# A change to a kernel

A Trainium2 kernel in Tile for eight cores. Each change is traced through the code before it is run; then its result is given, and at the end why.

## The inputs

From the reference program:

~~~python
kernel_name = 'mk_macaron_d1_jaxref_r8_d9d753'
~~~

The reference program's inputs, by name, type and shape, before any split over the cores:

~~~text
L0_attn_x: bfloat16 [32, 256, 128]
L0_attn_Wq: bfloat16 [128, 128]
L0_attn_Wk: bfloat16 [128, 128]
L0_attn_Wv: bfloat16 [128, 128]
L0_attn_Wo: bfloat16 [128, 128]
L0_attn_bo: bfloat16 [128]
L0_ffn_ln1_g: bfloat16 [128]
L0_ffn_ln1_b: bfloat16 [128]
L0_ffn_Wqkv: bfloat16 [128, 384]
L0_ffn_Wproj: bfloat16 [128, 128]
L0_ffn_ln2_g: bfloat16 [128]
L0_ffn_ln2_b: bfloat16 [128]
L0_ffn_Wgate: bfloat16 [128, 8]
L0_ffn_W1: bfloat16 [8, 128, 512]
L0_ffn_b1: bfloat16 [8, 512]
L0_ffn_W2: bfloat16 [8, 512, 128]
L0_ffn_b2: bfloat16 [8, 128]
~~~

## The kernel

This version passes the check below.

~~~python
import math
import ml_dtypes
import numpy as np
import concourse.bass as bass
from concourse import mybir
from concourse.kernels.custom_comms.mesh import tile_mesh_allgather_device
dt = mybir.dt
AF = mybir.ActivationFunctionType
ALU = mybir.AluOpType
AX = mybir.AxisListType
F32, F16, BF16 = dt.float32, dt.float16, dt.bfloat16
GROUP = [list(range(8))]
EPS = 1e-5
CAPACITY = 2048.0
def input_shard_spec():
    return {"L0_attn_x": (("core_a", "core_b", "hbm"), None, None)}
def _f32_consts():
    p = np.arange(128)
    f = (p % 64) // 8 % 4
    inv = (1.0 / 10000.0 ** (np.arange(0, 8, 2, dtype=np.float32) / np.float32(8.0))).astype(np.float32)
    ang = np.arange(256, dtype=np.float32)[None, :] * inv[f][:, None]
    cos, sin = np.cos(ang), np.sin(ang)
    sc = np.float32(1.0 / math.sqrt(8.0))
    expw = np.tile(8.0 - np.arange(8, dtype=np.float32), (128, 1))
    return np.concatenate([cos * sc, sin * sc, cos, sin, expw], axis=1).astype(np.float32)
def _bf16_consts():
    p = np.arange(128)
    ident = np.eye(128)
    tri = (p[:, None] <= p[None, :]).astype(np.float64)
    ones = np.ones((128, 128))
    return np.concatenate([ident, tri, ones], axis=1).astype(ml_dtypes.bfloat16)
BIG = 60000.0
def _f16_consts():
    sel = np.zeros((128, 4, 2, 64))
    for hp in range(2):
        sel[48 + hp, :, hp, :] = 1.0
    r = np.arange(64)
    sel[64:, :, :] = BIG * np.eye(64)[:, None, None, :]
    tq = np.zeros((128, 64))
    tk = np.zeros((128, 64))
    tq[64:] = -BIG * (r[None, :] < r[:, None])
    tk[64:] = -BIG * (r[None, :] > r[:, None])
    return np.concatenate([sel.reshape(128, 512), tq, tk], axis=1).astype(np.float16)
def kernel(tc, ins, outs):
    nc = tc.nc
    V, S, G, T = nc.vector, nc.scalar, nc.gpsimd, nc.tensor
    out = outs[0]
    PS = bass.MemoryType.PSUM
    cf_d = nc.inline_tensor(_f32_consts(), name="cf32")
    cb_d = nc.inline_tensor(_bf16_consts(), name="cbf16")
    rk_d = nc.inline_tensor(
        np.repeat((np.arange(8)[None, :] < np.arange(8)[:, None]).astype(np.float32), 8, axis=1), name="rkmask"
    )
    ch_d = nc.inline_tensor(_f16_consts(), name="cf16")
    with (
        tc.manual_schedule(engines={mybir.EngineType.PE, mybir.EngineType.Activation, mybir.EngineType.DVE}),
        tc.tile_pool(name="const", bufs=1) as cp,
        tc.tile_pool(name="state", bufs=1) as sp,
        tc.tile_pool(name="work", bufs=2) as wp,
        tc.tile_pool(name="small", bufs=3) as mp,
        tc.tile_pool(name="psm", bufs=2, space=PS) as psm,
        tc.tile_pool(name="pst", bufs=3, space=PS) as pst,
        tc.tile_pool(name="psx", bufs=2, space=PS) as psx,
        tc.tile_pool(name="pso", bufs=1, space=PS) as pso,
    ):
        cb = cp.tile([128, 128 * 3], BF16, name="cb")
        nc.scalar.dma_start(out=cb[:], in_=cb_d[:, :])
        xin = [cp.tile([128, 4, 128], BF16, name=f"xin{j}") for j in range(2)]
        xd = ins["L0_attn_x"][:, :, :].rearrange("b (q p) d -> p (b q) d", p=128)
        nc.sync.dma_start(out=xin[0][:], in_=xd[:, 0:4, :])
        rows = cp.tile([36, 128], BF16, name="rows")
        for i, k in enumerate(["L0_ffn_ln1_g", "L0_ffn_ln1_b", "L0_ffn_ln2_g", "L0_ffn_ln2_b"]):
            nc.sync.dma_start(out=rows[32 + i : 33 + i, :], in_=ins[k][:].rearrange("(o d) -> o d", o=1))
        nc.sync.dma_start(out=rows[0:32, :], in_=ins["L0_ffn_b1"][:, :].rearrange("e (c f) -> (e c) f", f=128))
        wqkv = cp.tile([128, 384], BF16, name="wqkv")
        nc.scalar.dma_start(out=wqkv[:], in_=ins["L0_ffn_Wqkv"][:, :])
        ch = cp.tile([128, 640], F16, name="ch")
        nc.scalar.dma_start(out=ch[:], in_=ch_d[:, :])
        cf = cp.tile([128, 1024 + 8], F32, name="cf")
        nc.scalar.dma_start(out=cf[:], in_=cf_d[:, :])
        nc.sync.dma_start(out=xin[1][:], in_=xd[:, 4:8, :])
        wproj = cp.tile([128, 128], BF16, name="wproj")
        nc.sync.dma_start(out=wproj[:], in_=ins["L0_ffn_Wproj"][:, :])
        wg = cp.tile([128, 8], BF16, name="wg")
        nc.sync.dma_start(out=wg[:], in_=ins["L0_ffn_Wgate"][:, :])
        bo = cp.tile([1, 128], BF16, name="bo")
        wa = cp.tile([128, 4, 128], BF16, name="wa")
        b2 = cp.tile([32, 4, 128], BF16, name="b2")
        rkm = cp.tile([128, 64], F32, name="rkm")
        w1 = cp.tile([128, 8, 512], BF16, name="w1")
        w2 = cp.tile([128, 8, 4, 128], BF16, name="w2")
        def load_rest():
            for e in range(0, 8, 2):
                nc.sync.dma_start(
                    out=w1[:, e : e + 2, :], in_=ins["L0_ffn_W1"][e : e + 2, :, :].rearrange("e d f -> d e f")
                )
                nc.sync.dma_start(
                    out=w2[:, e : e + 2, :, :],
                    in_=ins["L0_ffn_W2"][e : e + 2, :, :].rearrange("e (c f) d -> f e c d", f=128),
                )
                yield
            G.memset(b2[:], 0.0)
            for t in range(4):
                nc.sync.dma_start(out=b2[8 * t : 8 * t + 8, t, :], in_=ins["L0_ffn_b2"][:, :])
            yield
            pid = nc.sync.partition_id()
            nc.sync.dma_start(out=rkm[:], in_=rk_d[bass.ds(pid, 1), :].to_broadcast([128, 64]))
            yield
            for i, k in enumerate(["L0_attn_Wq", "L0_attn_Wk", "L0_attn_Wv", "L0_attn_Wo"]):
                nc.sync.dma_start(out=wa[:, i, :], in_=ins[k][:, :])
            nc.sync.dma_start(out=bo[:], in_=ins["L0_attn_bo"][:].rearrange("(o d) -> o d", o=1))
            yield
            for j in range(2):
                for hp in range(2):
                    G.tensor_copy(
                        perm(wap[:, j, :])[:, hp, :, :],
                        wa[:, j, :].rearrange("p (c h i) -> p h i c", h=2, i=8)[:, hp, :, :],
                    )
        tabs = (cf[:, 0:512], cf[:, 512:1024])
        expw = cf[:, 1024:1032]
        idb = cb[:, 0:128]
        trib = cb[:, 128:256]
        oneb = cb[:, 256:384]
        qd = [cp.tile([128, 2, 8, 256], F16, name=f"qd{j}") for j in range(3)]
        kz = [cp.tile([128, 8, 4, 2, 64], F16, name=f"kz{j}") for j in range(3)]
        kd = [cp.tile([128, 2, 8, 256], F16, name=f"kd{j}") for j in range(3)]
        qz = [cp.tile([128, 8, 4, 2, 64], F16, name=f"qz{j}") for j in range(3)]
        zsel = ch[:, 0:512].rearrange("p (o c) -> p o c", o=1).to_broadcast([128, 8, 512])
        def clear_copy(d):
            G.memset(d[:, 1, :, :].rearrange("p a t -> p (a t)").bitcast(F32), 0.0)
        def set_mask(eng, d, c0):
            m = ch[:, c0 : c0 + 64].rearrange("p (o c) -> p o c", o=1).to_broadcast([128, 32, 64])
            eng(d[:, 0, :, :].rearrange("p a (b t) -> p (a b) t", t=64), m)
        def set_select(eng, d):
            eng(d[:].rearrange("p a b h t -> p (a b h t)").rearrange("p (u c) -> p u c", c=512), zsel)
        nhalf = cp.tile([128, 8], F32, name="nhalf")
        V.memset(nhalf[:], -0.5)
        euler = cp.tile([128, 32], F32, name="euler")
        V.memset(euler[:], math.e)
        for d in (kd[0], kd[1]):
            clear_copy(d)
        id16 = cp.tile([128, 128], F16, name="id16")
        V.tensor_copy(id16[:], idb)
        id32 = cp.tile([128, 128], F32, name="id32")
        V.tensor_copy(id32[:], idb)
        scr = [nc.dram_tensor(f"scr{i}", [2, 2, 3, 8, 8, 256], F16) for i in range(12)]
        mscr = [nc.dram_tensor(f"mscr{i}", [2, 8, 4, 64], F16) for i in range(12)]
        vz = [cp.tile([128, 2, 4, 8, 18], F16, name=f"vz{j}") for j in range(2)]
        prob = [cp.tile([128, 6 * 512], F16, name=f"prob{i}") for i in range(2)]
        cols = cp.tile([128, 36], F32, name="cols")
        b1c = cols[:, 0:32].rearrange("p (e c) -> p e c", e=8)
        g1c, be1c, g2c, be2c = (cols[:, 32 + i : 33 + i] for i in range(4))
        perm = lambda a: a.rearrange("p (h i c) -> p h i c", h=2, i=8)
        wqr = cp.tile([128, 4, 128], BF16, name="wqr")
        wvf = cp.tile([128, 128], BF16, name="wvf")
        wap = cp.tile([128, 2, 128], BF16, name="wap")
        wv5 = wqkv[:].rearrange("p (c h s i) -> p s h i c", h=2, s=3, i=8)
        def prepare():
            set_mask(V.tensor_copy, kd[0], 576)
            yield
            prow = psm.tile([128, 36], BF16, tag="m", name="prow")
            T.transpose(prow[:], rows[:], idb[0:36, 0:36])
            V.tensor_copy(cols[:], prow[:])
            yield
            for j in (1, 0):
                r = perm(wqr[:, 2 * j + 1, :])
                for hp in range(2):
                    V.tensor_copy(perm(wqr[:, 2 * j, :])[:, hp, :, :], wv5[:, j, hp, :, :])
                    V.tensor_scalar(
                        out=r[:, hp, 0:4, :], in0=wv5[:, j, hp, 4:8, :], scalar1=-1.0, scalar2=None, op0=ALU.mult
                    )
                    V.tensor_copy(r[:, hp, 4:8, :], wv5[:, j, hp, 0:4, :])
            yield
            set_select(V.tensor_copy, qz[0])
            yield
            V.tensor_copy(
                wvf[:].rearrange("p (h i) -> p h i", i=8),
                wqkv[:].rearrange("p (h s i) -> p h s i", s=3, i=8)[:, :, 2, :],
            )
            for j in range(2):
                G.memset(vz[j][:].rearrange("p a b c d -> p (a b c d)").bitcast(F32), 0.0)
                for hp in range(2):
                    G.memset(vz[j][64 * hp : 64 * hp + 64, :, :, :, 9 * hp + 8 : 9 * hp + 9], 1.0)
            yield
            clear_copy(qd[0])
            set_mask(V.tensor_copy, qd[0], 512)
            yield
            set_select(V.tensor_copy, kz[0])
            yield
            set_mask(V.tensor_copy, kd[1], 576)
            yield
            set_select(V.tensor_copy, qz[1])
            clear_copy(qd[1])
            yield
            set_mask(V.tensor_copy, qd[1], 512)
            yield
            set_select(S.copy, kz[1])
            clear_copy(kd[2])
            yield
            set_mask(G.tensor_copy, kd[2], 576)
            set_select(S.copy, qz[2])
            yield
            clear_copy(qd[2])
            set_mask(G.tensor_copy, qd[2], 512)
            set_select(S.copy, kz[2])
            for t_ in prob:
                G.memset(t_[:, 2048:3072].bitcast(F32), 0.0)
            yield
        x = [sp.tile([128, 4, 128], F32, name=f"x{j}") for j in range(2)]
        xn = [sp.tile([128, 4, 128], F32, name=f"xn{j}") for j in range(2)]
        h2 = [sp.tile([128, 512], F16, name=f"h2_{j}") for j in range(2)]
        h2lo = [sp.tile([128, 512], F16, name=f"h2lo_{j}") for j in range(2)]
        saved = sp.tile([128, 8, 4, 128], F16, name="saved")
        clock, pending, beside = [0], [], []
        def later(n, fn):
            pending.append((clock[0] + n, fn))
        def slot():
            clock[0] += 1
            due = [e_ for e_ in pending if e_[0] <= clock[0]]
            for e_ in due:
                pending.remove(e_)
            for e_ in due:
                e_[1]()
            for g_ in list(beside):
                if next(g_, beside) is beside:
                    beside.remove(g_)
        def run(main):
            for _ in main:
                slot()
        def drain():
            while pending or beside:
                slot()
        def chain(*gens):
            for g_ in gens:
                yield from g_
        order = mybir.DependencyInfo(mybir.DependencyClass.NoSync, mybir.DependencyReason.DATA)
        def act(kind, *args, **kw):
            S.activation(*args, **kw)
        def stats(src, double):
            st = mp.tile([128, 2, 6], F32, tag="bst", name="bst")
            mv = mp.tile([128, 2, 2], F32, tag="mv", name="mv")
            for t in range(2):
                V.bn_stats(st[:, t, :], src[:, t, :])
                V.bn_aggr(mv[:, t, :], st[:, t, :])
            ve = mp.tile([128, 2, 2], F32, tag="ve", name="ve")
            V.tensor_scalar(out=ve[:, 0, :], in0=mv[:, :, 1], scalar1=EPS, scalar2=None, op0=ALU.add)
            if double:
                V.tensor_scalar(
                    out=ve[:, 1, :], in0=mv[:, :, 1], scalar1=1.0 + EPS, scalar2=EPS * EPS, op0=ALU.mult, op1=ALU.add
                )
            n = 2 if double else 1
            r = mp.tile([128, 2, 2], F32, tag="r", name="r")
            G.tensor_tensor(
                out=r[:, 0:n, :], in0=ve[:, 0:n, :], in1=nhalf[:, 0 : 2 * n].rearrange("p (a t) -> p a t", t=2), op=ALU.pow
            )
            return mv, r
        def normalize(dst, src, mv, r):
            nm = mp.tile([128, 2], F32, tag="nmr", name="nmr")
            V.scalar_tensor_tensor(out=nm[:], in0=mv[:, :, 0], scalar=-1.0, in1=r, op0=ALU.mult, op1=ALU.mult)
            for t in range(2):
                S.activation(dst[:, t, :], src[:, t, :], AF.Identity, bias=nm[:, t : t + 1], scale=r[:, t : t + 1])
        def turned(src):
            p = psm.tile([128, 256], F32, tag="m", name="ptr")
            for t in range(2):
                T.transpose(p[:, 128 * t : 128 * t + 128], src[:, t, :], id32[:])
            return p
        def affine(p, gcol, bcol):
            d32 = wp.tile([128, 256], F32, tag="d32", name="d32")
            if gcol is not None:
                S.activation(d32[:], p[:], AF.Identity, bias=bcol, scale=gcol)
            else:
                S.copy(d32[:], p[:])
            return d32
        def split(hi, lo, d32):
            V.tensor_copy(hi, d32[:])
            G.tensor_tensor(out=lo, in0=d32[:], in1=hi, op=ALU.subtract)
        LOAD, TURN = 13, 8
        SC = 1.0 / math.sqrt(8.0)
        flat = lambda a: a.rearrange("p (o f) -> p o f", o=1)
        max_done, score_done = {-3, -2, -1}, {-3, -2, -1}
        def front(A, b, fast=False):
            ly, rope = A["ly"], A["rope"]
            idx = 4 * ly + b
            j, bb = divmod(b, 2)
            while not A["ready"][b]:
                yield
            src = A["src"][j][:, 2 * bb : 2 * bb + 2, :]
            mv, r = stats(src, rope)
            yield
            yield
            xh = wp.tile([128, 2, 128], F32, tag="xh", name="xh")
            normalize(xh, src, mv, r[:, 1 if rope else 0, :])
            if rope:
                for t in range(2):
                    G.tensor_scalar(
                        out=xn[j][:, 2 * bb + t, :], in0=src[:, t, :], scalar1=mv[:, t, 0:1], scalar2=r[:, 0, t : t + 1],
                        op0=ALU.subtract, op1=ALU.mult,
                    )
            yield
            p = turned(xh)
            yield
            d32 = affine(p, g1c if rope else None, be1c)
            yield
            h16 = wp.tile([128, 256], F16, tag="h16", name="h16")
            hlo = wp.tile([128, 256], F16, tag="hlo", name="hlo")
            split(h16[:], hlo[:], d32)
            hdup = wp.tile([128, 4, 2, 64], F16, tag="hdup", name="hdup")
            G.tensor_copy(hdup[:], h16[:].rearrange("p (b o k) -> p b o k", b=4, o=1).to_broadcast([128, 4, 2, 64]))
            yield
            yield
            hl = wp.tile([128, 2, 3, 256], F16, tag="hl", name="hl")
            sd = scr[idx]
            def store(w):
                (V if fast else G).tensor_copy(hl[:, w, 2 if w else 1, :], hl[:, w, 0, :])
                for hp in range(2):
                    nc.sync.dma_start(
                        out=sd[w, hp, :, :, :, :].rearrange("s i c t -> (i c) s t"), in_=hl[64 * hp : 64 * hp + 64, w, :, :]
                    )
            if rope:
                for w in (1, 0):
                    p = psm.tile([128, 2, 256], F32, tag="m", name="pq")
                    for i in range(2):
                        T.matmul(p[:, i, :], wqr[:, 2 * w + i, :], h16[:], start=i == 0, stop=False)
                    for i in range(2):
                        T.matmul(p[:, i, :], wqr[:, 2 * w + i, :], hlo[:], start=False, stop=i == 1)
                    yield
                    t1 = wp.tile([128, 2, 256], F32, tag="t1", name="t1")
                    t3 = wp.tile([128, 256], F32, tag="t3", name="t3")
                    V.tensor_tensor(out=t1[:], in0=p[:], in1=tabs[w].rearrange("p (a t) -> p a t", a=2), op=ALU.mult)
                    (V if fast else G).tensor_tensor(out=t3[:], in0=t1[:, 0, :], in1=t1[:, 1, :], op=ALU.add)
                    if not fast:
                        yield
                    V.tensor_copy(hl[:, w, 0, :], t3[:])
                    (V if fast else G).tensor_tensor(
                        out=hl[:, w, 1 if w else 2, :], in0=t3[:], in1=hl[:, w, 0, :], op=ALU.subtract
                    )
                    store(w)
            else:
                p = psm.tile([128, 2, 256], F32, tag="m", name="pq")
                for i in range(2):
                    T.matmul(p[:, i, :], wap[:, i, :], h16[:], start=i == 0, stop=False)
                for i in range(2):
                    T.matmul(p[:, i, :], wap[:, i, :], hlo[:], start=False, stop=i == 1)
                yield
                for w in (1, 0):
                    f = 1.0 if w else SC
                    S.mul(hl[:, w, 0, :], p[:, w, :], f)
                    V.scalar_tensor_tensor(
                        out=hl[:, w, 1 if w else 2, :], in0=p[:, w, :], scalar=f, in1=hl[:, w, 0, :],
                        op0=ALU.mult, op1=ALU.subtract,
                    )
                    store(w)
            A["stored"].add(b)
            yield
            pv = psm.tile([128, 4, 128], F32, tag="m", name="pv")
            for kb in range(4):
                T.matmul(
                    pv[:, kb, :], hdup[:, kb, :, :].rearrange("p o k -> p (o k)"), wvf[:] if rope else wa[:, 2, :],
                    start=kb == 0, stop=kb == 3,
                )
            yield
            for hp in range(2):
                ps = slice(64 * hp, 64 * hp + 64)
                S.copy(
                    vz[j][ps, bb, :, :, 9 * hp : 9 * hp + 8],
                    pv[ps, :, :].rearrange("p k (c h i) -> p k c h i", h=2, i=8)[:, :, :, hp, :],
                )
        def load_maxima(A, b):
            idx = 4 * A["ly"] + b
            while b not in A["stored"] or idx - 3 not in max_done:
                yield
            n, sd = idx % 3, scr[idx]
            for hp in range(2):
                nc.sync.dma_start(
                    out=kd[n][8 * hp : 8 * hp + 8, :, :, :].rearrange("p c a t -> p c (a t)"),
                    in_=flat(sd[1, hp, 0, :, :, :].rearrange("i c t -> i (c t)")).to_broadcast([8, 2, 2048]),
                )
                nc.sync.dma_start(
                    out=qz[n][8 * hp : 8 * hp + 8, :, :, hp, :],
                    in_=sd[0, hp, 0, :, :, :].rearrange("i c (b t) -> i c b t", b=4),
                )
            A["loaded"][b] = clock[0]
        def load_scores(A, b):
            idx = 4 * A["ly"] + b
            while b not in A["loaded"] or idx - 3 not in score_done:
                yield
            n, sd = idx % 3, scr[idx]
            nc.sync.dma_start(
                out=qd[n][0:48, :, :, :].rearrange("p c a t -> p c (a t)"),
                in_=flat(sd[0, :, :, :, :, :].rearrange("h s i c t -> (h s i) (c t)")).to_broadcast([48, 2, 2048]),
            )
            for hp in range(2):
                nc.sync.dma_start(
                    out=kz[n][24 * hp : 24 * hp + 24, :, :, hp, :],
                    in_=sd[1, hp, :, :, :, :].rearrange("s i c (b t) -> (s i) c b t", b=4),
                )
            A["front"][b] = clock[0]
        def since(A, key, b, n):
            return b in A[key] and clock[0] >= A[key][b] + n
        def maxima(A, b):
            while not since(A, "loaded", b, LOAD) or 4 * A["ly"] + b - 3 not in score_done:
                yield
            for n in range(10):
                max_bank(A, b, n)
                yield
        raws = {}
        def max_bank(A, b, n):
            ly = A["ly"]
            m_ = (4 * ly + b) % 3
            gg, p = divmod(n, 5)
            if n == 0:
                raws[b] = mp.tile([128, 2, 5, 8], F32, tag="raw", name="raw")
            raw = raws[b]
            mx = psx.tile([128, 512], F32, tag="mx", name="mx")
            jobs = [(p, 3, 0), (p, 2, 256), (p, 0, 448)] if p < 4 else [(c, 1, 128 * c) for c in range(4)]
            for x_, (c, i, o) in enumerate(jobs):
                c += 4 * gg
                lw = qz[m_][:, c, i, :, :].rearrange("p h t -> p (h t)")
                if i:
                    T.matmul(
                        mx[:, o : o + 64 * i], lw, kd[m_][:, 1, c, 0 : 64 * i], start=x_ == 0, stop=False
                    )
                t0 = 64 * i
                T.matmul(
                    mx[:, o + 64 * i : o + 64 * i + 64], lw, kd[m_][:, 0, c, t0 : t0 + 64],
                    start=False, stop=x_ == len(jobs) - 1,
                )
            V.tensor_reduce(
                out=raw[:, gg, p, :], in_=mx[:].rearrange("p (s k) -> p s k", k=64), axis=AX.X, op=ALU.max, negate=True
            )
            if n == 9:
                nm = mp.tile([128, 2, 4, 4], F16, tag="nm", name="nm")
                G.tensor_copy(nm[:, :, :, 0], raw[:, :, 0:4, 7])
                V.tensor_reduce(out=nm[:, :, :, 3], in_=raw[:, :, 0:4, 0:4], axis=AX.X, op=ALU.min)
                V.tensor_reduce(out=nm[:, :, :, 2], in_=raw[:, :, 0:4, 4:7], axis=AX.X, op=ALU.min)
                V.tensor_reduce(
                    out=nm[:, :, :, 1], in_=raw[:, :, 4, :].rearrange("p g (c s) -> p g c s", s=2), axis=AX.X, op=ALU.min
                )
                ms = mscr[4 * ly + b]
                def turn():
                    pn = psm.tile([32, 128], F16, tag="m", name="pn")
                    T.transpose(pn[:], nm[:].rearrange("p g c i -> p (g c i)"), id16[:])
                    nmT = mp.tile([32, 128], F16, tag="nmT", name="nmT")
                    S.copy(nmT[:], pn[:])
                    nc.sync.dma_start(
                        out=ms[:, :, :, :].rearrange("h c i q -> (c i) h q"), in_=nmT[:].rearrange("p (h q) -> p h q", h=2)
                    )
                    nc.sync.dma_start(
                        out=qd[m_][48:50, :, :, :].rearrange("p c a t -> p c (a t)"),
                        in_=flat(ms[:, :, :, :].rearrange("h c i q -> h (c i q)")).to_broadcast([2, 2, 2048]),
                    )
                    A["maxed"][b] = clock[0]
                    max_done.add(4 * ly + b)
                later(1, turn)
        def score_bank(A, b, gg, p, pr):
            m_ = (4 * A["ly"] + b) % 3
            st = pst.tile([128, 512], F32, tag="st", name="st")
            if p < 4:
                jobs = [(p, 0, 0, 1, 0), (p, 0, 1, 3, 64), (p, 1, 2, 2, 256), (p, 2, 2, 1, 384), (p, 2, 3, 1, 448)]
            else:
                jobs = [(c, kb, kb, 1, 128 * c + 32 * (kb - 1)) for c in range(4) for kb in (1, 3)]
            for x_, (c, kb, qb, n, o) in enumerate(jobs):
                c += 4 * gg
                t0 = 64 * qb
                T.matmul(
                    st[:, o : o + 64 * n], kz[m_][:, c, kb, :, :].rearrange("p h t -> p (h t)"),
                    qd[m_][:, 0 if kb == qb else 1, c, t0 : t0 + 64 * n], start=x_ == 0, stop=x_ == len(jobs) - 1,
                )
            if p < 4:
                act("exp", pr[:, 512 * p : 512 * p + 512], st[:], AF.Exp)
            else:
                zp = pr[:, 2048:3072].rearrange("p (s z q) -> p s z q", z=2, q=64)
                act("exp", zp[:, :, 1, :], st[:].rearrange("p (s q) -> p s q", q=64), AF.Exp)
        def pv_pair(b, gg, p, pr, po):
            j, bb = divmod(b, 2)
            c = 4 * gg + p
            o, z = 512 * p, 2048 + 256 * p
            first = c == 0
            for qt, kb, o_ in (
                (0, 0, o), (0, 1, z), (1, 0, o + 128), (1, 1, o + 256), (1, 2, o + 384), (1, 3, z + 128),
            ):
                T.matmul(
                    po[:, qt, c, :], pr[:, o_ : o_ + 128], vz[j][:, bb, kb, c, :], start=first, stop=c == 7 and kb == 3,
                )
                first = False
        def weigh(b, po, wo, bias, emit):
            po4 = po[:].rearrange("p a c (h i) -> p a (c h) i", h=2)
            rl = mp.tile([128, 2, 16, 1], F32, tag="rl", name="rl")
            V.reciprocal(rl[:], po4[:, :, :, 8:9])
            on = wp.tile([128, 2, 16, 8], F16, tag="on", name="on")
            V.tensor_tensor(out=on[:], in0=po4[:, :, :, 0:8], in1=rl[:].to_broadcast([128, 2, 16, 8]), op=ALU.mult)
            def turn():
                pt = psm.tile([128, 256], F16, tag="m", name="pt")
                for qb in range(2):
                    T.transpose(pt[:, 128 * qb : 128 * qb + 128], on[:, qb, :, :].rearrange("p h i -> p (h i)"), id16[:])
                oT = wp.tile([128, 256], F16, tag="oT", name="oT")
                S.copy(oT[:], pt[:])
                def out_():
                    py = psm.tile([128, 2, 128], F32, tag="m", name="py")
                    for qb in range(2):
                        T.matmul(py[:, qb, :], oT[:, 128 * qb : 128 * qb + 128], wo, start=qb == 0, stop=qb == 1 and bias is None)
                    if bias is not None:
                        T.matmul(
                            py[:], oneb[0:1, :], bias.rearrange("p (o d) -> p o d", o=1).to_broadcast([1, 2, 128]),
                            start=False, stop=True,
                        )
                    emit(b, py)
                later(2, out_)
            later(2, turn)
        def scores(A, seqs, prev=None):
            po = A.get("po")
            for u in range(2 * seqs[0], 2 * seqs[-1] + 2):
                b, gg = divmod(u, 2)
                while not since(A, "front", b, LOAD) or not since(A, "maxed", b, TURN):
                    yield
                pr = prob[u % 2]
                for p in range(5):
                    score_bank(A, b, gg, p, pr)
                    if gg == 1 and p == 4:
                        score_done.add(4 * A["ly"] + b)
                    weigh_step(A, p)
                    yield
                A["prev"] = (b, gg, pr)
        def scores_end(A):
            for p in range(4):
                weigh_step(A, p)
                yield
        def weigh_step(A, p):
            if A.get("prev") is None or p == 4:
                return
            b, gg, pr = A["prev"]
            if gg == 0 and p == 0:
                A["po"] = pso.tile([128, 2, 8, 18], F32, tag="po", name="po")
            pv_pair(b, gg, p, pr, A["po"])
            if p == 3:
                A["prev"] = None
                if gg == 1:
                    weigh(b, A["po"], A["wo"], A["bias"], A["emit"])
        def tl(tag, dtype=F32):
            return mp.tile([128, 4, 8], dtype, tag=tag, name=tag)
        bc = lambda a: a.rearrange("p (t o) -> p t o", o=1).to_broadcast([128, 4, 8])
        ew = expw.rearrange("p (o e) -> p o e", o=1).to_broadcast([128, 4, 8])
        def onehot(src, mxv, tag):
            w = tl(tag + "w")
            V.tensor_tensor(out=w[:], in0=src, in1=bc(mxv), op=ALU.is_equal)
            V.tensor_tensor(out=w[:], in0=w[:], in1=ew, op=ALU.mult)
            wm = mp.tile([128, 4], F32, tag=tag + "m", name=tag + "m")
            V.tensor_reduce(out=wm[:], in_=w[:], axis=AX.X, op=ALU.max)
            oh = tl(tag + "o")
            V.tensor_tensor(out=oh[:], in0=w[:], in1=bc(wm[:]), op=ALU.is_equal)
            return oh
        def route(j, pg, chosen, done):
            lg = tl("lg")
            V.tensor_copy(lg[:], pg[:])
            mx1 = mp.tile([128, 4], F32, tag="mx1", name="mx1")
            V.tensor_reduce(out=mx1[:], in_=lg[:], axis=AX.X, op=ALU.max)
            ex = tl("ex")
            V.tensor_tensor(out=ex[:], in0=lg[:], in1=bc(mx1[:]), op=ALU.subtract)
            ee = tl("ee")
            if j == 0:
                S.activation(ee[:], ex[:], AF.Exp)
            oh1 = onehot(lg[:], mx1[:], "o1")
            l2 = tl("l2")
            V.scalar_tensor_tensor(out=l2[:], in0=oh1[:], scalar=-3e38, in1=lg[:], op0=ALU.mult, op1=ALU.add)
            mx2 = mp.tile([128, 4], F32, tag="mx2", name="mx2")
            V.tensor_reduce(out=mx2[:], in_=l2[:], axis=AX.X, op=ALU.max)
            oh2 = onehot(l2[:], mx2[:], "o2")
            mkb = mp.tile([128, 4, 8], BF16, tag=f"mkb{j}", name="mkb")
            V.tensor_tensor(out=mkb[:], in0=oh1[:], in1=oh2[:], op=ALU.add)
            chosen(mkb)
            def gates():
                sm = mp.tile([128, 4], F32, tag="sm", name="sm")
                V.tensor_reduce(out=sm[:], in_=ee[:], axis=AX.X, op=ALU.add)
                rs_ = mp.tile([128, 4], F32, tag="rs_", name="rs_")
                V.reciprocal(rs_[:], sm[:])
                ge = mp.tile([128, 4, 8], F32, tag=f"ge{j}", name="ge")
                V.tensor_tensor(out=ge[:], in0=ee[:], in1=bc(rs_[:]), op=ALU.mult)
                V.tensor_tensor(out=ge[:], in0=ge[:], in1=mkb[:], op=ALU.mult)
                done(ge)
            def power():
                G.tensor_tensor(out=ee[:], in0=euler[:].rearrange("p (t e) -> p t e", t=4), in1=ex[:], op=ALU.pow)
                later(11, gates)
            later(*((3, power) if j else (1, gates)))
        def ffn(ly, finish, ready, src):
            A = {
                "ly": ly, "rope": True, "wo": wproj[:], "bias": None, "ready": ready, "src": src,
                "stored": set(), "loaded": {}, "front": {}, "maxed": {},
            }
            ge, mkb, kept = {}, {}, {}
            def emit(b, py):
                j, bb = divmod(b, 2)
                xs = xn[j][:, 2 * bb : 2 * bb + 2, :]
                cs = slice(256 * bb, 256 * bb + 256)
                V.tensor_tensor(out=xs, in0=xs, in1=py[:], op=ALU.add)
                mv, r = stats(xs, False)
                box = {}
                def s1():
                    box["xh"] = wp.tile([128, 2, 128], F32, tag="xh", name="xh")
                    normalize(box["xh"], xs, mv, r[:, 0, :])
                def s2():
                    box["p"] = turned(box["xh"])
                def s3():
                    box["d"] = affine(box["p"], g2c, be2c)
                def s4():
                    split(h2[j][:, cs], h2lo[j][:, cs], box["d"])
                    if bb == 1:
                        A["h2"].add(j)
                def s5():
                    pg = psm.tile([128, 4, 8], F32, tag="m", name="pg")
                    for t in range(4):
                        ts_ = slice(128 * t, 128 * t + 128)
                        T.matmul(pg[:, t, :], h2[j][:, ts_], wg[:], start=t == 0, stop=False)
                    for t in range(4):
                        ts_ = slice(128 * t, 128 * t + 128)
                        T.matmul(pg[:, t, :], h2lo[j][:, ts_], wg[:], start=False, stop=t == 3)
                    later(1, lambda: route(j, pg, lambda m_: mkb.update({j: m_}), lambda g_: ge.update({j: g_})))
                for n, fn in ((2, s1), (3, s2), (4, s3), (5, s4)):
                    later(n, fn)
                if bb == 1:
                    later(7, s5)
            A["emit"], A["h2"] = emit, set()
            def settle():
                while len(mkb) < 2:
                    yield
                tot = psm.tile([128, 8], F32, tag="m", name="tot")
                for t in range(8):
                    T.matmul(tot[:], oneb, mkb[t // 4][:, t % 4, :], start=t == 0, stop=t == 7)
                mine = mp.tile([128, 8], F32, tag="mine", name="mine")
                V.tensor_copy(mine[:], tot[:])
                every = mp.tile([128, 8, 8], F32, tag="every", name="every")
                tile_mesh_allgather_device(tc, every[:], mine[:], "R p f -> S p R f", replica_groups=GROUP)
                yield
                pcs = []
                for j in range(2):
                    pc = psm.tile([128, 4, 8], F32, tag="m", name="pc")
                    T.matmul(pc[:], trib, mkb[j][:], start=True, stop=False)
                    for d in range(1, 4):
                        T.matmul(pc[:, d:4, :], oneb, mkb[j][:, 0 : 4 - d, :], start=False, stop=j == 0 and d == 3)
                    if j:
                        for t in range(4):
                            T.matmul(
                                pc[:], oneb, mkb[0][:, t : t + 1, :].to_broadcast([128, 4, 8]), start=False, stop=t == 3
                            )
                    cn = mp.tile([128, 4, 8], F32, tag=f"cn{j}", name="cn")
                    V.tensor_copy(cn[:], pc[:])
                    pcs.append(cn)
                    yield
                for _ in range(16):
                    yield
                while len(ge) < 2:
                    yield
                wev = mp.tile([128, 8, 8], F32, tag="wev", name="wev")
                V.tensor_tensor(out=wev[:], in0=every[:], in1=rkm[:].rearrange("p (r e) -> p r e", r=8), op=ALU.mult)
                off = mp.tile([128, 8], F32, tag="off", name="off")
                V.tensor_reduce(out=off[:], in_=wev[:].rearrange("p r e -> p e r"), axis=AX.X, op=ALU.add)
                lim = mp.tile([128, 1, 8], F32, tag="lim", name="lim")
                V.tensor_scalar(out=lim[:, 0, :], in0=off[:], scalar1=-1.0, scalar2=CAPACITY, op0=ALU.mult, op1=ALU.add)
                keep = {}
                for j in (1, 0):
                    keep[j] = tl(f"keep{j}")
                    V.tensor_tensor(out=keep[j][:], in0=pcs[j][:], in1=lim[:].to_broadcast([128, 4, 8]), op=ALU.is_le)
                    gk = mp.tile([128, 4, 8], F32, tag=f"gk{j}", name="gk")
                    V.tensor_tensor(out=gk[:], in0=ge[j][:], in1=keep[j][:], op=ALU.mult)
                    kept[j] = gk
                yield
                kp = mp.tile([128, 4, 8], F16, tag="kp", name="kp")
                V.tensor_copy(kp[:], keep[0][:])
                for j in (1, 0):
                    pgt = psm.tile([32, 128], F32, tag="m", name="pgt")
                    T.transpose(pgt[:], kept[j][:].rearrange("p t e -> p (t e)"), id32[:])
                    geT = mp.tile([32, 128], F16, tag=f"geT{j}", name="geT")
                    V.tensor_copy(geT[:], pgt[:])
                    yield
                    if j == 0:
                        while A["saved"] < 8:
                            yield
                        for e in range(0, 8, 2):
                            V.tensor_tensor(
                                out=saved[:, e : e + 2, :, :], in0=saved[:, e : e + 2, :, :],
                                in1=kp[:, :, e : e + 2].rearrange("p t (e o) -> p e t o", o=1).to_broadcast([128, 2, 4, 128]),
                                op=ALU.mult,
                            )
                            yield
                    pb2 = psm.tile([128, 4, 128], F32, tag="m", name="pb2")
                    T.matmul(pb2[:], geT[:], b2[:], start=True, stop=j == 1)
                    if j == 0:
                        for e in range(8):
                            T.matmul(pb2[:], id16[:], saved[:, e, :, :], start=False, stop=e == 7)
                        yield
                    V.tensor_tensor(out=xn[j][:], in0=xn[j][:], in1=pb2[:], op=ALU.add)
                    yield
                finish(0)
            A["settle"], A["saved"] = settle, 0
            def moe():
                units = [(j, e) for j in range(2) for e in range(8)]
                pe = None
                for i in range(17):
                    if i < 16:
                        j, e = units[i]
                        while j not in A["h2"]:
                            yield
                        hm = prob[i % 2][:, 0:2048].rearrange("p (c t) -> p c t", c=4)
                    if i:
                        pj, pe_ = units[i - 1]
                        phm = prob[(i - 1) % 2][:, 0:2048].rearrange("p (c t) -> p c t", c=4)
                        while pj not in (ge if pj == 0 else kept):
                            yield
                        pe = psx.tile([128, 4, 128], F32, tag="mx", name="pe")
                    for c in range(4):
                        if i < 16:
                            ph = pst.tile([128, 512], F32, tag="st", name="ph")
                            T.matmul(ph[:], w1[:, e, 128 * c : 128 * c + 128], h2[j][:], start=True, stop=True)
                            S.activation(hm[:, c, :], ph[:], AF.Gelu, bias=b1c[:, e, c : c + 1])
                        if i:
                            for f in range(4):
                                T.matmul(
                                    pe[:, c, :], phm[:, f, 128 * c : 128 * c + 128], w2[:, pe_, f, :],
                                    start=c == 0 and f == 0, stop=c == 3 and f == 3,
                                )
                            if c == 3 and pj == 0:
                                V.tensor_tensor(
                                    out=saved[:, pe_, :, :], in0=pe[:],
                                    in1=ge[0][:, :, pe_ : pe_ + 1].to_broadcast([128, 4, 128]), op=ALU.mult,
                                )
                                A["saved"] += 1
                            elif c == 3:
                                for t in range(4):
                                    V.scalar_tensor_tensor(
                                        out=xn[1][:, t, :], in0=pe[:, t, :], scalar=kept[1][:, t, pe_ : pe_ + 1],
                                        in1=xn[1][:, t, :], op0=ALU.mult, op1=ALU.add,
                                    )
                        yield
                finish(1)
            A["moe"] = moe
            return A
        def finish_first(j):
            V.scalar_tensor_tensor(out=x[j][:], in0=xn[j][:], scalar=0.5, in1=xin[j][:], op0=ALU.mult, op1=ALU.add)
            for bb in range(2):
                A2["ready"][2 * j + bb] = True
        def emit_mid(b, py):
            j, bb = divmod(b, 2)
            xs = x[j][:, 2 * bb : 2 * bb + 2, :]
            V.tensor_tensor(out=xs, in0=xs, in1=py[:], op=ALU.add)
            A3["ready"][b] = True
        od = out[:, :, :].rearrange("(r b) (q p) d -> p r (b q) d", r=8, p=128)
        def finish_last(j):
            xo = sp.tile([128, 512], BF16, name=f"xo{j}")
            V.scalar_tensor_tensor(
                out=xo[:].rearrange("p (t d) -> p t d", t=4), in0=xn[j][:], scalar=0.5, in1=x[j][:],
                op0=ALU.mult, op1=ALU.add,
            )
            gat = kd[j][:].rearrange("p a c t -> p (a c t)").rearrange("p (r f) -> p r f", r=8).bitcast(BF16)
            tile_mesh_allgather_device(tc, gat, xo[:], "R p f -> S p R f", replica_groups=GROUP)
            for r in range(8):
                nc.sync.dma_start(
                    out=od[:, r, 4 * j : 4 * j + 4, :], in_=gat[:, r, :].rearrange("p (t d) -> p t d", t=4)
                )
        A1 = ffn(0, finish_first, [True] * 4, xin)
        A2 = {
            "ly": 1, "rope": False, "wo": wa[:, 3, :], "bias": bo[0:1, :], "emit": emit_mid, "ready": [False] * 4,
            "src": x, "stored": set(), "loaded": {}, "front": {}, "maxed": {},
        }
        A3 = ffn(2, finish_last, [False] * 4, x)
        beside.append(prepare())
        run(front(A1, 0, fast=True))
        layers = [(A, b) for A in (A1, A2, A3) for b in range(4)]
        beside.append(chain(*(load_maxima(*l) for l in layers)))
        beside.append(chain(*(load_scores(*l) for l in layers)))
        beside.append(chain(front(A1, 1), front(A1, 2), front(A1, 3)))
        beside.append(load_rest())
        run(maxima(A1, 0))
        run(maxima(A1, 1))
        for k in range(2):
            beside.append(chain(*(front(A, b) for A in (A2, A3) for b in (k, 2 + k))))
        beside.append(chain(*(maxima(*l) for l in layers[2:])))
        run(scores(A1, range(4)))
        beside.append(scores_end(A1))
        beside.append(A1["settle"]())
        run(A1["moe"]())
        run(scores(A2, range(4)))
        beside.append(scores_end(A2))
        run(scores(A3, range(4)))
        beside.append(scores_end(A3))
        beside.append(A3["settle"]())
        run(A3["moe"]())
        drain()
~~~

## The check

Each version is built for the chip and then run in the instruction-level simulator with its race detector on. The run must end, and the outputs must be finite and agree with the reference within bounds. A version can fail by a data race, a semaphore race, a deadlock, NaN or inf, wrong values, a read of memory that it has not written, or a refusal by the build. The simulator fills memory that was never written with NaN and refuses most reads of bytes that still belong to an earlier tile. Tile gives a tile its slot at its first write; tiles of one tag take their slots in the order in which the code first writes them, while other ready work may be reordered; a deadlock over slots is found when the kernel is built.

## Change 1, to the kernel above

~~~diff
--- before.py
+++ after.py
@@ -241,6 +241,7 @@
             mv = mp.tile([128, 2, 2], F32, tag="mv", name="mv")
             for t in range(2):
                 V.bn_stats(st[:, t, :], src[:, t, :])
+            for t in range(2):
                 V.bn_aggr(mv[:, t, :], st[:, t, :])
             ve = mp.tile([128, 2, 2], F32, tag="ve", name="ve")
             V.tensor_scalar(out=ve[:, 0, :], in0=mv[:, :, 1], scalar1=EPS, scalar2=None, op0=ALU.add)
@@ -278,6 +279,9 @@
         SC = 1.0 / math.sqrt(8.0)
         flat = lambda a: a.rearrange("p (o f) -> p o f", o=1)
         max_done, score_done = {-3, -2, -1}, {-3, -2, -1}
+        def wait(n):
+            for _ in range(n):
+                yield
         def front(A, b, fast=False):
             ly, rope = A["ly"], A["rope"]
             idx = 4 * ly + b
@@ -286,8 +290,7 @@
                 yield
             src = A["src"][j][:, 2 * bb : 2 * bb + 2, :]
             mv, r = stats(src, rope)
-            yield
-            yield
+            yield from wait(1 if fast else 3)
             xh = wp.tile([128, 2, 128], F32, tag="xh", name="xh")
             normalize(xh, src, mv, r[:, 1 if rope else 0, :])
             if rope:
@@ -296,7 +299,7 @@
                         out=xn[j][:, 2 * bb + t, :], in0=src[:, t, :], scalar1=mv[:, t, 0:1], scalar2=r[:, 0, t : t + 1],
                         op0=ALU.subtract, op1=ALU.mult,
                     )
-            yield
+            yield from wait(1 if fast else 4)
             p = turned(xh)
             yield
             d32 = affine(p, g1c if rope else None, be1c)
@@ -306,8 +309,7 @@
             split(h16[:], hlo[:], d32)
             hdup = wp.tile([128, 4, 2, 64], F16, tag="hdup", name="hdup")
             G.tensor_copy(hdup[:], h16[:].rearrange("p (b o k) -> p b o k", b=4, o=1).to_broadcast([128, 4, 2, 64]))
-            yield
-            yield
+            yield from wait(1 if fast else 3)
             hl = wp.tile([128, 2, 3, 256], F16, tag="hl", name="hl")
             sd = scr[idx]
             def store(w):
@@ -451,7 +453,7 @@
                     )
                     A["maxed"][b] = clock[0]
                     max_done.add(4 * ly + b)
-                later(1, turn)
+                later(3, turn)
         def score_bank(A, b, gg, p, pr):
             m_ = (4 * A["ly"] + b) % 3
             st = pst.tile([128, 512], F32, tag="st", name="st")
@@ -505,8 +507,8 @@
                             start=False, stop=True,
                         )
                     emit(b, py)
-                later(2, out_)
-            later(2, turn)
+                later(3, out_)
+            later(4, turn)
         def scores(A, seqs, prev=None):
             po = A.get("po")
             for u in range(2 * seqs[0], 2 * seqs[-1] + 2):
@@ -614,14 +616,15 @@
                         ts_ = slice(128 * t, 128 * t + 128)
                         T.matmul(pg[:, t, :], h2lo[j][:, ts_], wg[:], start=False, stop=t == 3)
                     later(1, lambda: route(j, pg, lambda m_: mkb.update({j: m_}), lambda g_: ge.update({j: g_})))
-                for n, fn in ((2, s1), (3, s2), (4, s3), (5, s4)):
+                for n, fn in ((3, s1), (7, s2), (8, s3), (9, s4)):
                     later(n, fn)
                 if bb == 1:
-                    later(7, s5)
+                    later(13, s5)
             A["emit"], A["h2"] = emit, set()
             def settle():
                 while len(mkb) < 2:
                     yield
+                yield from wait(7)
                 tot = psm.tile([128, 8], F32, tag="m", name="tot")
                 for t in range(8):
                     T.matmul(tot[:], oneb, mkb[t // 4][:, t % 4, :], start=t == 0, stop=t == 7)
@@ -762,11 +765,12 @@
         }
         A3 = ffn(2, finish_last, [False] * 4, x)
         beside.append(prepare())
+        beside.append(front(A1, 1, fast=True))
         run(front(A1, 0, fast=True))
         layers = [(A, b) for A in (A1, A2, A3) for b in range(4)]
         beside.append(chain(*(load_maxima(*l) for l in layers)))
         beside.append(chain(*(load_scores(*l) for l in layers)))
-        beside.append(chain(front(A1, 1), front(A1, 2), front(A1, 3)))
+        beside.append(chain(front(A1, 2), front(A1, 3)))
         beside.append(load_rest())
         run(maxima(A1, 0))
         run(maxima(A1, 1))
~~~

### Trace

**Step 1. The hunks in order.**
- `stats`: both `bn_stats` now come before both `bn_aggr`; tiles `bst`, `mv`.
- New helper `wait(n)`, a generator with n yields.
- `front`: the pause after `stats` becomes 1 (fast) or 3; after `normalize` 1 or 4; after `split` 1 or 3. Tags `xh`, `hl`, psm `m`.
- `max_bank`: `later(3, turn)` instead of 1; psm `pn`, `qd[m_][48:50]`, `maxed`.
- `weigh`: `turn` at 4, `out_` at 3; psm `pt`, `py`.
- `emit`: s1..s4 at 3, 7, 8, 9 and s5 at 13; `settle` pauses 7 more slots.
- Top level: `front(A1, 1, fast=True)` joins `beside` after `prepare()`, beside front 0; the later chain holds only fronts 2 and 3.

**Step 2. `stats`.** `st[:, t, :]` has its own columns per t, and both are written before either `bn_aggr` reads them. Same engine, tiles tracked by Tile, so the semaphores follow. Nothing is lost.

**Step 3. How many slots does front 0 take now?** `run` advances main, then calls `slot()`, which runs due pending entries and then `beside` in list order. Yields of the fast front: after stats 1, after xn 2, after `turned` 3, after `affine` 4, after `split` 5, after the w=1 matmuls 6 (`if not fast: yield` is skipped), after the w=0 matmuls 7, after `A["stored"].add(b)` 8, after `pv` 9. The tenth call ends it. So `run(front(A1, 0, fast=True))` makes 9 slots; the old code, with two double pauses, made 11.

**Step 4. What has `prepare` traced by then?** One segment per slot:
1 `kd[0]` mask; 2 `cols`; 3 `wqr`; 4 `qz[0]`; 5 `wvf` and `vz`; 6 `qd[0]`; 7 `kz[0]`; 8 `kd[1]` mask; 9 `qz[1]` select and clear of `qd[1]`; 10 `qd[1]` mask; 11 `set_select(S.copy, kz[1])` and clear of `kd[2]`; 12 `kd[2]`, `qz[2]`; 13 the rest.
After 9 slots, segments 10 to 13 are still to come. Before, segment 11 had been traced.

**Step 5. Do the fast fronts read constants before they are written?** Main call 4 (`affine`, `g1c`) follows slot 2, where `cols` was written. Call 6 reads `wqr`, slot 3. Call 9 reads `wvf`, slot 5. Call 10 writes `vz[0]` after the memsets of slot 5. Front 1 runs after `prepare` in each slot, so it is no earlier. `xin[0]` covers b=0 and b=1. All are written first.

**Step 6. Slots of the tags with two fronts in lockstep.** `xh`, `h16`, `hlo`, `hdup`, `hl` have bufs=2 and two users. For psm `m`: call 3 opens p of front 0, slot 3 opens p of front 1, call 4 and slot 4 read them. At call 7 front 0 reads its p before opening the next, and slot 7 does so for front 1. `prow` in slot 2 is read at once. No third tile is open together with two others, so no slot cycle shows here.

**Step 7. When may sequence 1 be loaded?** Front 1 is at segment 8 in slot 8, so `A["stored"].add(b)` for b=1 happens in slot 8. After run ends, the load chains are appended. `run(maxima(A1, 0))` yields first, and slot 10 runs in this order: `prepare` segment 10 (`qd[1]` mask), the last segment of front 1 (`vz`), then the `load_maxima` chain. For b=0 its condition holds and it ends without a yield. The chain goes on to b=1: 1 is in `stored`, and `idx - 3` = -2 is in `max_done`. It writes `kd[1]` and `qz[1]` rows 0:16, after their fills in segments 8 and 9. Those two are in order. For b=2 it yields.

**Step 8. Is `load_scores` for b=1 also after its fills?** Same slot 10: for b=0, `loaded` was just set, and `qd[0]`, `kz[0]` were filled in slots 6 and 7. The chain continues to b=1: 1 is in `loaded`, -2 is in `score_done`, so it issues the DMA into `qd[n][0:48, ...]` (n=1, mask traced moments earlier in segment 10) and then `out=kz[n][24 * hp : 24 * hp + 24, :, :, hp, :]` with n=1. The fill of `kz[1]` is segment 11, which is traced in slot 11.
So the program order is: K rows DMAed into `kz[1]`, then `set_select(S.copy, kz[1])`, whose destination is `d[:]`, all 128 partitions. Tile keeps the write-after-write order as written: the copy waits for the DMA and then overwrites it. No race arises; the order is simply the wrong one.

**Step 9. What stands in `kz[1]` afterwards?** `_f16_consts` sets `sel[48 + hp, :, hp, :] = 1.0` and `sel[64:]` to the BIG identity; rows 0..47 are zero. The K data of sequence 1, layer 0, are gone, and nothing reloads them before `score_bank(A1, 1, ...)`; the next load of `kz[1]` is for idx 4. Then `st` holds only the row-48/49 term (the negated maximum from `qd`) plus the causal mask. The maxima themselves are right, since `qz[1]` and `kd[1]` are intact. Every permitted key gets `exp(-max)`; after `weigh` divides by the sum, attention is uniform over the causal prefix.

**Step 10. Finite or NaN?** The values are written zeros, so no unwritten read. exp goes to F16: a maximum above about 17 would underflow to a zero sum, a strongly negative one would overflow. With layer-normed inputs scaled by 1/sqrt(8), moderate maxima are more likely, giving finite numbers. The wrong attention enters `xn[0]`, the routing of 256 tokens per core, and both later layers.

**Step 11. Buffers 0 and 2.** Buffer 0 was filled by slot 7. Front 2 is slow and is stored well past slot 13, so buffer 2 is filled before its load. Only `kz[1]` is hit.

**Step 12. The longer delays.** `xh` now lives four slots. Emits of one layer come ten main steps apart, A2 has no `xh` in `emit_mid`, and at most two are seen open: the two chained fronts, or one front and an emit. With `later(3, turn)`, a `pn` traced while two lockstep fronts each hold a psm `m` tile would cycle. Maxima start at least 13 slots after the load and take ten more, which places `turn` after the companion fronts' short phases in the cases followed, though not every alignment was counted. `s5` at 13 follows `s4` at 9, and `settle` still waits on `mkb` and `ge`. No certain fault here.

**Step 13. Weighing.** The overwritten `kz[1]` follows from host trace order alone and happens on every schedule. A slot cycle over psm `m` is only a possibility, and NaN by underflow depends on the data. The forecast is finite but wrong outputs, unless weights are so small that uniform attention stays within bounds.

Verdict before the run: it gives wrong values (chance of passing: 5 in 100).

### Result

The version deadlocked.

~~~text
concourse.bass_interp.DeadlockException: Deadlock detected!
Tile pt_3490 (needed by I-3491, InstMatmult from kernel.py::497) is waiting for a slot of tag 'm' of pool 'psm' (bufs=2); all of that tag's slots are held by ptr_3482, pv_3485.
If the tiles on a line above must be live at the same time, raise bufs= for their tag or give some of them another tag.
Core 0, ins I-3492, InstMatmult from kernel.py::497 deadlocked waiting for instruction I-3491, InstMatmult from kernel.py::497 to start in instruction I-3492
Core 0, ins I-3494, InstTensorCopy from kernel.py::499 deadlocked waiting for instruction I-3492, InstMatmult from kernel.py::497 to complete in instruction I-3494
Core 0, ins I-3494, InstTensorCopy from kernel.py::499 deadlocked waiting for instruction I-3491, InstMatmult from kernel.py::497 to complete in instruction I-3494
Core 0, ins I-3496, InstActivation from kernel.py::271 deadlocked waiting for instruction I-3494, InstTensorCopy from kernel.py::499 to start in instruction I-3496
Core 0, ins I-3497, InstTensorCopy from kernel.py::366 deadlocked waiting for instruction I-3496, InstActivation from kernel.py::271 to start in instruction I-3497
Core 0, ins I-3498, InstTensorCopy from kernel.py::366 deadlocked waiting for instruction I-3497, InstTensorCopy from kernel.py::366 to start in instruction I-3498
Core 0, ins I-3501, InstMatmult from kernel.py::422 deadlocked waiting for instruction I-3492, InstMatmult from kernel.py::497 to start in instruction I-3501
Core 0, ins I-3502, InstMatmult from kernel.py::426 deadlocked waiting for instruction I-3501, InstMatmult from kernel.py::422 to start in instruction I-3502
Core 0, ins I-3503, InstMatmult from kernel.py::422 deadlocked waiting for instruction I-3501, InstMatmult from kernel.py::422 to start in instruction I-3503
Core 0, ins I-3503, InstMatmult from kernel.py::422 deadlocked waiting for instruction I-3502, Ins
~~~

## Trying a fix

The `weigh` transpose `pt_3490` needs a `psm` slot; `ptr_3482` (front's `turned`) and `pv_3485` hold both. `S.copy(oT)` waits for I-3492; Activation queues the freeing `affine` (I-3496) and `vz` copies (I-3497, I-3498) behind it. The text is cut. Likely layer A3: weighing at c starts front at c+7; `ptr` opens at 7+7, `pv` at 7+17. Fronts 1 and 2, ten apart, open both at c1+24. `scores_end` weighs sequence 3 at c1+21, so `later(4, turn)` lands at c1+25 before both reads. The longer waits made this alignment. Two fronts plus one short tile need three slots; `pst` tiles are read at once, so it can give its bank. Step 8's `kz[1]` fault is independent: its fill must precede slot 10's load.

~~~diff
--- before.py
+++ after.py
@@ -59,6 +59,6 @@
         tc.tile_pool(name="work", bufs=2) as wp,
         tc.tile_pool(name="small", bufs=3) as mp,
-        tc.tile_pool(name="psm", bufs=2, space=PS) as psm,
-        tc.tile_pool(name="pst", bufs=3, space=PS) as pst,
+        tc.tile_pool(name="psm", bufs=3, space=PS) as psm,
+        tc.tile_pool(name="pst", bufs=2, space=PS) as pst,
         tc.tile_pool(name="psx", bufs=2, space=PS) as psx,
         tc.tile_pool(name="pso", bufs=1, space=PS) as pso,
@@ -194,5 +194,4 @@
             yield
             set_mask(V.tensor_copy, qd[1], 512)
-            yield
             set_select(S.copy, kz[1])
             clear_copy(kd[2])
~~~

PSUM stays at 3+2+2+1 = 8 banks. At most two fronts hold `m` tiles, emits do not overlap fronts, and every `pt`, `py` or `pn` is read at once, so a third slot suffices. Each `st` and `ph` is read in the step that opens it, so two slots cannot cycle. Removing one yield fills `kz[1]` in slot 10 ahead of the loads. A slot cycle in another tag, or an uncounted alignment, remains the risk. Chance of passing: 82 in 100.

The patched version passed the check.

The pass confirms that three `psm` slots and the earlier `kz[1]` fill suffice together; neither hunk was tested alone, and the patched version was not run on a chip. It cures the cycle, gives up one `pst` slot and keeps every new delay. A smaller delay in `later(4, turn)` would not part them, since it moves the fronts' start by as much as it moves `turn`. By the same count, `later(2, out_)` in place of `later(3, out_)` would open both front tiles at c1+23 and read them at c1+24, before `turn` at c1+25, for this alignment alone; that was not run. "Emits do not overlap fronts" is false: `emit_mid` runs beside A3's front 1, but holds no `m` tile across slots.

## Why change 1 failed

The rule comes from the code: `manual_schedule` lists Activation, so its queue keeps code order, and `slot()` runs `pending` before `beside`. A due `turn` therefore goes ahead of readers in `beside` of tiles opened in the slot before. The old delays kept them apart: at A2's end front 1 opened `pv` at c1+16, front 2 opened `ptr` at c1+17, and `turn` came at c1+23.

On a chip. The build stops while the instructions are being ordered, so no program exists and nothing reaches a chip.

The trace in hindsight. Step 12 went wrong: "not every alignment was counted", yet it ended "No certain fault here". It tested `pn` against two fronts, but not `pt`, although `later(4, turn)` was in the diff. Its rule that such a `pn` "would cycle" is also too wide: a cycle needs the readers of the held tiles to wait for `pn` or for work behind it, and a rope front's `pq` is read on DVE by `V.tensor_tensor`, which does not queue behind `S.copy(nmT[:], pn[:])`. It took emits as "ten main steps apart" and missed that the last `weigh` of a layer runs in `scores_end`, after the clock has moved. Step 13 therefore ranked a build-time cycle below wrong values.

The `kz[1]` overwrite of steps 8 and 9 holds in trace order, but no run showed its effect. The patched version does not have it: the fill is now traced in segment 10 of `prepare`, ahead of the load in the same slot.

To carry over. When delays that decide when a PSUM tile is opened change, and the reader's engine keeps code order, count by slot every tile of the tag still open when another is first written, including callbacks queued at a layer's end by side generators.
